# Thinned semaphore waits in the attention hand-off and the expert FFN loop, with the FFN residual add moved from GpSimd to VectorE

A Trainium2 kernel in raw Bass, reviewed for correctness before it was run.

## The reference

~~~python
import numpy as np
import jax
import jax.numpy as jnp
def _softmax(x, axis=-1):
    return jax.nn.softmax(x, axis=axis)
def _gelu(x):
    return jax.nn.gelu(x, approximate=True)
def _silu(x):
    return jax.nn.silu(x)
def _sigmoid(x):
    return jax.nn.sigmoid(x)
def _layernorm(x, axis=-1, eps=1e-05):
    m = jnp.mean(x, axis=axis, keepdims=True)
    v = jnp.var(x, axis=axis, keepdims=True)
    return (x - m) / jnp.sqrt(v + eps)
def _scatter_add(tgt, idx, src, axis=0):
    return tgt.at[idx].add(src)
def _segment_sum(src, seg, n):
    return jax.ops.segment_sum(src, seg, n)
kernel_name = 'mk_adaln_d2_jaxref_r8_3ee3b4'
def setup_inputs(seed: int=0):
    np.random.seed(seed)
    _w = jnp.asarray
    def _L0_attn_setup():
        import math
        import jax, jax.numpy as jnp
        import numpy as np
        B, N, D, H = (8, 128, 256, 16)
        d = D // H
        key = jax.random.key(seed)
        ks = jax.random.split(key, 4)
        scale = 1.0 / math.sqrt(D)
        x = jax.random.normal(ks[0], (B, N, D), dtype=jnp.float32)
        Wq = jax.random.normal(ks[1], (D, D), dtype=jnp.float32) * scale
        Wk = jax.random.normal(ks[2], (D, D), dtype=jnp.float32) * scale
        Wv = jax.random.normal(ks[3], (D, D), dtype=jnp.float32) * scale
        bq = jnp.zeros((D,), dtype=jnp.float32)
        bk = jnp.zeros((D,), dtype=jnp.float32)
        bv = jnp.zeros((D,), dtype=jnp.float32)
        return {'x': x, 'Wq': Wq, 'bq': bq, 'Wk': Wk, 'bk': bk, 'Wv': Wv, 'bv': bv}
    _L0_attn_in = _L0_attn_setup()
    def _L0_ffn_setup():
        import jax, jax.numpy as jnp
        import numpy as np
        B, S, H, I, E, TOP_K, NS = (2, 256, 256, 176, 8, 2, 2)
        SI = I * NS
        INIT = 0.02
        key = jax.random.key(seed)
        ks = jax.random.split(key, 9)
        f32 = jnp.float32
        return {'hidden_states': jax.random.normal(ks[0], (B, S, H), f32), 'router_w': jax.random.normal(ks[1], (E, H), f32) * INIT, 'gate_w': jax.random.normal(ks[2], (E, H, I), f32) * INIT, 'up_w': jax.random.normal(ks[3], (E, H, I), f32) * INIT, 'down_w': jax.random.normal(ks[4], (E, I, H), f32) * INIT, 's_gate_w': jax.random.normal(ks[5], (H, SI), f32) * INIT, 's_gate_b': jnp.zeros((SI,), f32), 's_up_w': jax.random.normal(ks[6], (H, SI), f32) * INIT, 's_up_b': jnp.zeros((SI,), f32), 's_down_w': jax.random.normal(ks[7], (SI, H), f32) * INIT, 's_down_b': jnp.zeros((H,), f32)}
    _L0_ffn_in = _L0_ffn_setup()
    _L0_c = _w((lambda *s: np.random.randn(*s).astype(np.float32) * 0.05)(1, 256))
    _L0_wmod = _w((lambda *s: np.random.randn(*s).astype(np.float32) * 0.05)(256, 6 * 256) * 256 ** (-0.5))
    def _L1_attn_setup():
        import jax, jax.numpy as jnp
        import numpy as np
        import math
        D = 32
        N = 256
        B = 8
        N_PLUS_1 = 256
        key = jax.random.key(seed)
        k1, k2, k3, k4, k5 = jax.random.split(key, 5)
        scale = 1.0 / math.sqrt(D)
        return {'Z_in': jax.random.normal(k1, (B, D + 1, N), dtype=jnp.float32), 'A_l': jax.random.normal(k2, (D, D), dtype=jnp.float32) * scale, 'r_l': jax.random.normal(k3, (1,), dtype=jnp.float32), 'B_l': jax.random.normal(k4, (D, D), dtype=jnp.float32) * scale, 'C_l': jax.random.normal(k5, (D, D), dtype=jnp.float32) * scale}
    _L1_attn_in = _L1_attn_setup()
    def _L1_ffn_setup():
        import jax, jax.numpy as jnp
        import numpy as np
        def binarize_weight(w):
            alpha = jnp.mean(jnp.abs(w), axis=tuple(range(1, w.ndim)), keepdims=True)
            bw = jnp.where(w >= 0, 1.0, -1.0) * alpha
            return jax.lax.stop_gradient(bw - w) + w
        key = jax.random.key(seed)
        k1, k2, k3 = jax.random.split(key, 3)
        in_features, out_features = (256, 256)
        x = jax.random.normal(k1, (8, 256, in_features), dtype=jnp.float32)
        std = np.sqrt(2.0 / out_features).astype(np.float32)
        weight = jax.random.normal(k2, (out_features, in_features), dtype=jnp.float32) * std
        bias = jax.random.normal(k3, (out_features,), dtype=jnp.float32) * 0.01
        return {'x': x, 'weight': weight, 'bias': bias}
    _L1_ffn_in = _L1_ffn_setup()
    _L1_c = _w((lambda *s: np.random.randn(*s).astype(np.float32) * 0.05)(1, 256))
    _L1_wmod = _w((lambda *s: np.random.randn(*s).astype(np.float32) * 0.05)(256, 6 * 256) * 256 ** (-0.5))
    _d = {'L0_attn_x': _L0_attn_in['x'], 'L0_attn_Wq': _L0_attn_in['Wq'], 'L0_attn_bq': _L0_attn_in['bq'], 'L0_attn_Wk': _L0_attn_in['Wk'], 'L0_attn_bk': _L0_attn_in['bk'], 'L0_attn_Wv': _L0_attn_in['Wv'], 'L0_attn_bv': _L0_attn_in['bv'], 'L0_ffn_router_w': _L0_ffn_in['router_w'], 'L0_ffn_gate_w': _L0_ffn_in['gate_w'], 'L0_ffn_up_w': _L0_ffn_in['up_w'], 'L0_ffn_down_w': _L0_ffn_in['down_w'], 'L0_ffn_s_gate_w': _L0_ffn_in['s_gate_w'], 'L0_ffn_s_gate_b': _L0_ffn_in['s_gate_b'], 'L0_ffn_s_up_w': _L0_ffn_in['s_up_w'], 'L0_ffn_s_up_b': _L0_ffn_in['s_up_b'], 'L0_ffn_s_down_w': _L0_ffn_in['s_down_w'], 'L0_ffn_s_down_b': _L0_ffn_in['s_down_b'], 'L0_c': _L0_c, 'L0_wmod': _L0_wmod, 'L1_attn_A_l': _L1_attn_in['A_l'], 'L1_attn_r_l': _L1_attn_in['r_l'], 'L1_attn_B_l': _L1_attn_in['B_l'], 'L1_attn_C_l': _L1_attn_in['C_l'], 'L1_ffn_weight': _L1_ffn_in['weight'], 'L1_ffn_bias': _L1_ffn_in['bias'], 'L1_c': _L1_c, 'L1_wmod': _L1_wmod}
    _x0 = _d['L0_attn_x']
    _d['L0_attn_x'] = jax.random.normal(jax.random.fold_in(jax.random.key(seed), 1), (1, 2048, 256), dtype=_x0.dtype)
    del _x0
    return _d
def reference(L0_attn_x, L0_attn_Wq, L0_attn_bq, L0_attn_Wk, L0_attn_bk, L0_attn_Wv, L0_attn_bv, L0_ffn_router_w, L0_ffn_gate_w, L0_ffn_up_w, L0_ffn_down_w, L0_ffn_s_gate_w, L0_ffn_s_gate_b, L0_ffn_s_up_w, L0_ffn_s_up_b, L0_ffn_s_down_w, L0_ffn_s_down_b, L0_c, L0_wmod, L1_attn_A_l, L1_attn_r_l, L1_attn_B_l, L1_attn_C_l, L1_ffn_weight, L1_ffn_bias, L1_c, L1_wmod):
    def _L0_attn_ref(x, Wq, bq, Wk, bk, Wv, bv):
        import math
        import jax, jax.numpy as jnp
        import numpy as np
        B, N, D, H = (8, 128, 256, 16)
        d = D // H
        Bn, Nn, Dn = x.shape
        q = (x @ Wq + bq).reshape(Bn, Nn, H, d)
        k = (x @ Wk + bk).reshape(Bn, Nn, H, d)
        v = (x @ Wv + bv).reshape(Bn, Nn, H, d)
        scores = jnp.einsum('bnhd,bmhd->bnmh', q, k) / math.sqrt(d)
        att = jax.nn.softmax(scores, axis=2)
        attval = jnp.einsum('bnmh,bmhd->bnhd', att, v).reshape(Bn, Nn, Dn)
        return attval + x
    def _L0_ffn_ref(hidden_states, router_w, gate_w, up_w, down_w, s_gate_w, s_gate_b, s_up_w, s_up_b, s_down_w, s_down_b):
        import jax, jax.numpy as jnp
        import numpy as np
        B, S, H, I, E, TOP_K, NS = (2, 256, 256, 176, 8, 2, 2)
        SI = I * NS
        INIT = 0.02
        b, s, h = hidden_states.shape
        x = hidden_states.reshape(-1, h)
        T = x.shape[0]
        num_experts = router_w.shape[0]
        logits = x @ router_w.T
        probs = jax.nn.softmax(logits.astype(jnp.float32), axis=-1)
        topk_w, topk_idx = jax.lax.top_k(probs, TOP_K)
        topk_w = topk_w / jnp.sum(topk_w, axis=-1, keepdims=True)
        combine = jnp.zeros((T, num_experts), probs.dtype)
        combine = combine.at[jnp.arange(T)[:, None], topk_idx].add(topk_w)
        def expert_step(acc, ws):
            gw, uw, dw, ce = ws
            out = jax.nn.silu(x @ gw) * (x @ uw) @ dw
            return (acc + ce[:, None].astype(out.dtype) * out, None)
        moe_out, _ = jax.lax.scan(expert_step, jnp.zeros_like(x), (gate_w, up_w, down_w, combine.T))
        shared = jax.nn.silu(x @ s_gate_w + s_gate_b) * (x @ s_up_w + s_up_b) @ s_down_w + s_down_b
        return (moe_out + shared).reshape(b, s, h)
    def _L1_attn_ref(Z_in, A_l, r_l, B_l, C_l):
        import jax, jax.numpy as jnp
        import numpy as np
        import math
        D = 32
        N = 256
        B = 8
        N_PLUS_1 = 256
        X = Z_in[:, :D, :]
        Y = Z_in[:, D:, :]
        U = jnp.einsum('ij,bjn->bin', B_l, X)
        W = jnp.einsum('ij,bjn->bin', C_l, X)
        scores = jnp.einsum('bdn,bdm->bnm', U, W)
        att = jax.nn.relu(scores)
        att = att.at[:, N_PLUS_1 - 1, N_PLUS_1 - 1].set(0.0)
        X_att = jnp.einsum('bdn,bnm->bdm', X, att)
        X_out = X + jnp.einsum('ij,bjm->bim', A_l, X_att)
        Y_out = Y + r_l * jnp.einsum('bdn,bnm->bdm', Y, att)
        return jnp.concatenate([X_out, Y_out], axis=1)
    def _L1_ffn_ref(x, weight, bias):
        import jax, jax.numpy as jnp
        import numpy as np
        def binarize_weight(w):
            alpha = jnp.mean(jnp.abs(w), axis=tuple(range(1, w.ndim)), keepdims=True)
            bw = jnp.where(w >= 0, 1.0, -1.0) * alpha
            return jax.lax.stop_gradient(bw - w) + w
        bw = binarize_weight(weight)
        return jnp.einsum('bsi,oi->bso', x, bw) + bias
    x = L0_attn_x
    mod = (_silu(L0_c) @ L0_wmod).reshape(L0_c.shape[0], 6, 1, -1)
    sa, ca, ga, sb, cb, gb = (mod[:, 0], mod[:, 1], mod[:, 2], mod[:, 3], mod[:, 4], mod[:, 5])
    ga = (2 * (ga >= 0) - 1) * jnp.maximum(jnp.abs(ga), 0.25)
    gb = (2 * (gb >= 0) - 1) * jnp.maximum(jnp.abs(gb), 0.25)
    h = _layernorm(x, axis=-1) * (1 + ca) + sa
    x = x + ga * _L0_attn_ref(h, L0_attn_Wq, L0_attn_bq, L0_attn_Wk, L0_attn_bk, L0_attn_Wv, L0_attn_bv)
    h = _layernorm(x, axis=-1) * (1 + cb) + sb
    x = x + gb * _L0_ffn_ref(h, L0_ffn_router_w, L0_ffn_gate_w, L0_ffn_up_w, L0_ffn_down_w, L0_ffn_s_gate_w, L0_ffn_s_gate_b, L0_ffn_s_up_w, L0_ffn_s_up_b, L0_ffn_s_down_w, L0_ffn_s_down_b)
    mod = (_silu(L1_c) @ L1_wmod).reshape(L1_c.shape[0], 6, 1, -1)
    sa, ca, ga, sb, cb, gb = (mod[:, 0], mod[:, 1], mod[:, 2], mod[:, 3], mod[:, 4], mod[:, 5])
    ga = (2 * (ga >= 0) - 1) * jnp.maximum(jnp.abs(ga), 0.25)
    gb = (2 * (gb >= 0) - 1) * jnp.maximum(jnp.abs(gb), 0.25)
    h = _layernorm(x, axis=-1) * (1 + ca) + sa
    x = x + ga * _L1_attn_ref(h, L1_attn_A_l, L1_attn_r_l, L1_attn_B_l, L1_attn_C_l)
    h = _layernorm(x, axis=-1) * (1 + cb) + sb
    x = x + gb * _L1_ffn_ref(h, L1_ffn_weight, L1_ffn_bias)
    return x
_drawn_inputs = setup_inputs
def setup_inputs(seed=0):
    import zlib
    import numpy as np
    out = dict(_drawn_inputs(seed))
    spreads = {'L0_attn_bq': (0.0, 0.8),
     'L0_attn_bk': (0.0, 2.0),
     'L0_attn_bv': (0.0, 0.1),
     'L0_ffn_s_gate_b': (0.0, 0.8),
     'L0_ffn_s_up_b': (0.0, 0.8),
     'L0_ffn_s_down_b': (0.0, 0.431)}
    factors = {'L0_ffn_router_w': 8.0,
     'L0_ffn_gate_w': 8.0,
     'L0_ffn_up_w': 8.0,
     'L0_ffn_down_w': 8.0,
     'L0_ffn_s_gate_w': 6.185,
     'L0_ffn_s_up_w': 6.212,
     'L0_ffn_s_down_w': 6.019,
     'L1_ffn_weight': 3.994,
     'L1_ffn_bias': 200.0}
    for name, (base, spread) in spreads.items():
        noise = np.random.default_rng([zlib.crc32(name.encode()), seed]).standard_normal(out[name].shape)
        drawn = base * np.exp(spread * noise) if base else spread * noise
        out[name] = jnp.asarray(drawn.astype(out[name].dtype))
    for name, factor in factors.items():
        out[name] = (out[name] * factor).astype(out[name].dtype)
    return out
~~~

## The kernel before

This version passed the check below.

Parts that the change does not touch are left out, as marked.

~~~python
import struct
from contextlib import ExitStack
import concourse.bass as bass
import numpy as np
from concourse import mybir
F32 = mybir.dt.float32
BF16 = mybir.dt.bfloat16
ALU = mybir.AluOpType
ACT = mybir.ActivationFunctionType
AX = mybir.AxisListType
P = 128
T, D = 2048, 256
KT = D // P
NT = T // P
CH = 512
NC = T // CH
TPC = CH // P
H, DH = 16, 16
G = 4
NG = H // G
NU = NC * NG
MT = T // P
BLK = 6
KR = BLK * DH
NM = 3
Q_PART = (0, 0, 1, 0, 2, 1)
K_PART = (0, 1, 0, 2, 0, 1)
VW = 32
E, I, SI = 8, 176, 352
IE = E * I // P
IA = E * I + SI
NI = -(-IA // P)
LAST = IA - (NI - 1) * P
DX = 32
EPS = 1e-5
LEAD = 4
MI = G * TPC
def build(nc, x_in, wq, bq, wk, bk, wv, bv, routerT, gate_w, up_w, down_w, sg_w, sg_b, su_w, su_b,
# ... lines 39 to 52 left out
    with ctx:
# ... lines 54 to 59 left out
        GCA, GSA, GA, GB = range(4)
# ... lines 61 to 120 left out
        RGA = 4
# ... lines 122 to 135 left out
        ps = ctx.enter_context(nc.psum_tensor("ps", [P, 8, CH], F32))
        names = {}
        def sem(name):
            names[name] = ctx.enter_context(nc.semaphore(name))
# ... lines 140 to 172 left out
        kd = nc.dram_tensor("k_parts", (3, D, T), BF16, kind="Internal").ap()
        qd = nc.dram_tensor("q_parts", (3, D, T), BF16, kind="Internal").ap()
# ... lines 175 to 179 left out
        def _(sp):
# ... lines 181 to 223 left out
            sp.wait_ge(qd_out, 16 * KT * NC)
            sp.wait_ge(nm_s, 1)
            store_max(0)
            sp.wait_ge(nm_in, 16 * NM)
            for v in range(2, G):
                load_q(v, 0)
                sp.wait_ge(q_in, 16 * BLK * (v + 1))
                sp.wait_ge(nm_s, v)
                store_max(v - 1)
                sp.wait_ge(nm_in, 16 * NM * v)
            for v in range(G, NU):
# ... lines 235 to 237 left out
                sp.wait_ge(q_in, 16 * BLK * (v + 1))
                sp.wait_ge(nm_s, v)
                store_max((v - 1) % NG)
                sp.wait_ge(nm_in, 16 * NM * v)
            sp.wait_ge(nm_s, NU)
            store_max(NG - 1)
            sp.wait_ge(sc_ps, G * MT * (NU - 3))
            sp.dma_start(wg_sb[:, :, 0:E * I].rearrange("p k (e i) -> p k e i", e=E)[:, 0],
                         gate_w.rearrange("e (k p) i -> k p e i", p=P)[0]).then_inc(ffw_in[0], 16)
            sp.dma_start(wg_sb[:, :, 0:E * I].rearrange("p k (e i) -> p k e i", e=E)[:, 1],
                         gate_w.rearrange("e (k p) i -> k p e i", p=P)[1]).then_inc(ffw_in[0], 16)
            sp.dma_start(wg_sb[:, :, E * I:IA], sg_w.rearrange("(k p) i -> p k i", p=P)).then_inc(ffw_in[0], 16)
            sp.wait_ge(sc_ps, G * MT * (NU - 2))
            sp.dma_start(wu_sb[:, :, 0:E * I].rearrange("p k (e i) -> p k e i", e=E)[:, 0],
                         up_w.rearrange("e (k p) i -> k p e i", p=P)[0]).then_inc(ffw_in[1], 16)
            sp.dma_start(wu_sb[:, :, 0:E * I].rearrange("p k (e i) -> p k e i", e=E)[:, 1],
                         up_w.rearrange("e (k p) i -> k p e i", p=P)[1]).then_inc(ffw_in[1], 16)
            sp.dma_start(wu_sb[:, :, E * I:IA], su_w.rearrange("(k p) i -> p k i", p=P)).then_inc(ffw_in[1], 16)
            sp.wait_ge(sc_ps, G * MT * (NU - 1))
            sp.dma_start(wd_sb[:, 0:IE, :], down_w.rearrange("e i d -> (e i) d").rearrange("(t p) d -> p t d", p=P)
                         ).then_inc(ffw_in[2], 16)
            sp.dma_start(wd_sb[:, IE:NI - 1, :], sd_w[0:(NI - 1 - IE) * P, :].rearrange("(t p) d -> p t d", p=P)
                         ).then_inc(ffw_in[2], 16)
            sp.dma_start(wd_sb[0:LAST, NI - 1, :], sd_w[(NI - 1 - IE) * P:SI, :]).then_inc(ffw_in[2], 16)
            sp.wait_ge(pv_s, MT * NU)
            sp.dma_start(wmod_sb[:], wmod1.rearrange("(k p) n -> p k n", p=P)).then_inc(mod1_in, 16)
            sp.wait_ge(att_s, NU)
            sp.dma_start(sdb_row[:], sd_b.unsqueeze(0).to_broadcast([P, D])).then_inc(l1_in, 16)
            sp.dma_start(b1_row[:], b1.unsqueeze(0).to_broadcast([P, D])).then_inc(l1_in, 16)
# ... lines 267 to 272 left out
        def _(pe):
# ... lines 274 to 338 left out
            def max_row(v, n_pairs):
                pe.wait_ge(nmx_s, v + 1)
                pe.wait_ge(mx_read, n_pairs)
                nc.tensor.transpose(ps[0:MI, 2, 0:P], nmx[:], ident[:]).then_inc(nmT_ps, 1)
            def unit(u, g, ahead, first=False):
                pe.wait_ge(nm_in, (u + 1) * (16 * NM))
                for t in range(MT):
# ... lines 346 to 367 left out
                    if t == 3 and not first:
# ... lines 369 to 371 left out
                        for j in range(TPC):
                            last = nc.tensor.transpose(ps[:, 0, P * j:P * (j + 1)], o_sb[:, P * j:P * (j + 1)], ident[:])
                        last.then_inc(oT_ps, 1)
                    if t == 13 and ahead >= 1:
                        max_row(u + 1, (u + 2) * (2 * MI) + (4 if ahead >= 2 else 0))
# ... lines 377 to 396 left out
            for i in range(LEAD):
                for p in range(2):
                    if i == 0 and p == 1:
                        pe.wait_ge(nmT_s, 1)
                    maxima(1, i, p, 2 * MI + 2 * i + p)
# ... lines 402 to 409 left out
            for g in range(1, NG):
                unit(NU - NG + g, g, min(2, NG - 1 - g))
            pe.wait_ge(p_s, NU * G * MT)
            weigh(NG - 1, MT - 1)
            pe.wait_ge(o_s, NU)
            pe.wait_ge(oT_s, NU - 1)
            for j in range(TPC):
                last = nc.tensor.transpose(ps[:, 0, P * j:P * (j + 1)], o_sb[:, P * j:P * (j + 1)], ident[:])
            last.then_inc(oT_ps, 1)
            pe.wait_ge(mod1_in, 16)
            pe.wait_ge(cb_ready, 2)
            modulation(1)
            pe.wait_ge(oT_s, NU)
            for c in range(NC):
                transposes(1, c)
            pe.wait_ge(hT_s, KT * ln(2, 0))
            for t in range(NT):
                for k in range(KT):
                    last = nc.tensor.matmul(ps[:, 2, E * t:E * (t + 1)], hT[:, k, P * t:P * (t + 1)], rw[:, k, :],
# ... lines 429 to 434 left out
                for j in range(TPC):
                    last = nc.tensor.transpose(ps[0:E, c % 2, P * j:P * (j + 1)], lg[:, TPC * c + j, :], ident[:])
                last.then_inc(ce_ps, 1)
            pe.wait_ge(ceT_s, NC)
            pe.wait_ge(sel_s, 1)
            for n, count in enumerate((48, 48, 48)):
                pe.wait_ge(ffw_in[n], count)
            pe.wait_ge(mrow_ready, 2)
            with pe.Fori(0, NC) as c:
                def down(it):
                    rows = P if it < NI - 1 else LAST
                    pe.wait_ge(hid_s, c * NI + it + 1)
                    if it == 0:
                        pe.wait_ge(y_read, c)
                    for j in range(TPC):
                        last = nc.tensor.matmul(ps[:, 6 + j // 2, D * (j % 2):D * (j % 2 + 1)],
                                                hid[0:rows, it % 2, P * j:P * (j + 1)], wd_sb[0:rows, it, :],
                                                start=it == 0 and j % 2 == 0, stop=it == NI - 1, skip_group_check=True)
                    last.then_inc(hid_used, 1)
                for it in range(NI):
                    rows = P if it < NI - 1 else LAST
                    pe.wait_ge(hid_s, c * NI + max(it - 1, 0))
                    for w, b in ((wg_sb, 0), (wu_sb, 2)):
                        for k in range(KT):
                            last = nc.tensor.matmul(ps[0:rows, b + it % 2, :], w[:, k, P * it:P * it + rows],
                                                    hT[:, k, bass.ts(c, CH)], start=k == 0, stop=k == KT - 1)
                    last.then_inc(gu_ps, 1)
                    if it < IE:
                        if it == 0:
                            pe.wait_ge(hid_s, c * NI)
                        nc.tensor.matmul(ps[:, 4 + it % 2, :], sel[:, P * it:P * (it + 1)], ceT[:, bass.ts(c, CH)],
                                         start=True, stop=True).then_inc(cb_ps, 1)
                    if it >= 1:
                        down(it - 1)
                down(NI - 1)
            pe.wait_ge(y_s, NT)
            pe.wait_ge(y_read, NC)
            transposes(2, 0)
            pe.wait_ge(ux_s, 1)
            for n, w in enumerate((BT_sb, CT_sb)):
                last = nc.tensor.matmul(ps[0:DX, 2, D * n:D * (n + 1)], w[:], ux[:], start=True, stop=True)
            last.then_inc(uw_ps, 1)
            for c in range(1, NC):
                transposes(2, c)
            pe.wait_ge(uw_s, 1)
            for n in range(KT):
                last = nc.tensor.matmul(ps[:, 3, D * n:D * (n + 1)], uu[:, P * n:P * (n + 1)], ww[:], start=True, stop=True)
            last.then_inc(s1_ps, 1)
# ... lines 483 to 489 left out
            pe.wait_ge(hT_s, KT * ln(3, 0))
            for t in range(NT):
                if t >= 2:
                    pe.wait_ge(za_read, t - 1)
# ... lines 494 to 500 left out
            def feed(c):
                pe.wait_ge(hT_s, KT * (ln(3, c) + 1))
                for j in range(TPC):
                    t = TPC * c + j
                    if t >= 2:
                        pe.wait_ge(f_read, t - 1)
                    else:
                        pe.wait_ge(uw_s, 1)
                        pe.wait_ge(relu_s, 1)
                    for k in range(KT):
                        last = nc.tensor.matmul(ps[:, 2 + t % 2, 0:D], hT[:, k, P * t:P * (t + 1)], bwT[:, k, :],
# ... lines 512 to 520 left out
        def _(act):
# ... lines 522 to 527 left out
            for dst, src in small:
                act.dma_start(dst, src, allow_slow_non_contiguous=True).then_inc(small_in, 16)
            act.wait_ge(bias0, 1)
            n_small = len(small)
            for b_sb, b in ((bg, sg_b), (bu, su_b)):
                act.dma_start(b_sb[:, IE:NI - 1], b[0:(NI - 1 - IE) * P].rearrange("(t p) -> p t", p=P),
                              allow_slow_non_contiguous=True).then_inc(small_in, 16)
                act.dma_start(b_sb[0:LAST, NI - 1:NI], b[(NI - 1 - IE) * P:SI].unsqueeze(1)).then_inc(small_in, 16)
            act.wait_ge(mod_in, 32)
            act.wait_ge(small_in, 16 * (n_small + 4))
            for n in range(2):
                last = nc.scalar.activation(c_sil[n][:], c_col[n][:], ACT.Silu)
# ... lines 540 to 546 left out
            def modulate(n, c):
                q = ln(n, c)
                first = 0 if n % 2 == 0 else 6
                for ft in range(KT):
                    act.wait_ge(tr_ps, KT * q + ft + 1)
# ... lines 552 to 569 left out
                    proj(KT * (c - 1) + ft, bk_col, ft)
            for ft in range(KT):
                proj(KT * (NC - 1) + ft, bk_col, ft)
            for c in range(NC):
                for ft in range(KT):
                    proj(KT * NC + KT * c + ft, bq_col, ft)
            def max_rows(v):
                act.wait_ge(nmT_ps, v + 1)
                act.wait_ge(nm_s, v)
                nc.scalar.activation(nm32[:], ps[0:MI, 2, 0:P], ACT.Copy).then_inc(nmT_s, 1)
            def leave_output(u):
                act.wait_ge(pv_s, (u + 1) * MT)
                act.wait_ge(oT_ps, u)
                nc.scalar.activation(o_sb[:], ps[:, 7, :], ACT.Copy).then_inc(o_s, 1)
            def leave_transposed(u):
                act.wait_ge(oT_ps, u + 1)
                act.wait_ge(att_s, u)
                nc.scalar.activation(o_tm[:].rearrange("p j k w -> p (j k w)"), ps[:, 0, :], ACT.Copy).then_inc(oT_s, 1)
            def unit(u, first, ahead):
                for t in range(MT):
                    if t == 1 and not first:
                        leave_output(u - 1)
                    if t == 4 and not first:
                        leave_transposed(u - 1)
                    if t == 14 and ahead >= 1:
                        max_rows(u + 1)
                    for k in range(G):
                        act.wait_ge(sc_ps, u * (G * MT) + G * t + k + 1)
                        if k == 0 and not (first and t < 2):
                            act.wait_ge(pv_s, u * MT + t - 1)
                        nc.scalar.activation(prob[:, t % 2, k, :], ps[:, 4 + k % 3, :], ACT.Exp,
# ... lines 601 to 603 left out
            unit(0, True, 2)
            with act.Fori(1, NU - 2) as u:
                unit(u, False, 2)
            unit(NU - 2, False, 1)
            unit(NU - 1, False, 0)
            leave_output(NU - 1)
            leave_transposed(NU - 1)
            for c in range(NC):
                deviation(1, c)
                if c == 0:
                    act.wait_ge(mcol_ready, 1)
                modulate(1, c)
            act.wait_ge(rt, 2)
            nc.scalar.activation(pr[:], lg[:], ACT.Exp).then_inc(exp_s, 1)
            with act.Fori(0, NC) as c:
                for it in range(NI):
                    rows = P if it < NI - 1 else LAST
                    act.wait_ge(gu_ps, c * NI + it + 1)
                    act.wait_ge(hid_s, c * NI + max(it - 1, 0))
                    nc.scalar.activation(sig[0:rows, it % 2, :], ps[0:rows, it % 2, :], ACT.Silu,
                                         bias=bg[0:rows, it:it + 1]).then_inc(sig_s, 1)
            for c in range(NC):
                deviation(2, c)
                modulate(2, c)
            act.wait_ge(s1_ps, 1)
            nc.scalar.activation(att[:].rearrange("p k m -> p (k m)"), ps[:, 3, :], ACT.Relu).then_inc(relu_s, 1)
            for c in range(NC):
                deviation(3, c)
                modulate(3, c)
        @block.vector
        def _(dve):
            steps = [0]
            def then(ins):
                steps[0] += 1
                ins.then_inc(rows_step, 1)
                dve.wait_ge(rows_step, steps[0])
            dve.wait_ge(small_in, 0)
            for b_sb in (bg, bu):
                last = nc.vector.memset(b_sb[:], 0.0)
            last.then_inc(bias0, 1)
            def statistics(n, c):
                q = ln(n, c)
                if q >= 1:
                    dve.wait_ge(var_s, TPC * q)
                for j in range(TPC):
                    nc.vector.bn_stats(bn_st[:, j, :], x[:, TPC * c + j, :]).then_inc(bn_s, 1)
                dve.wait_ge(bn_s, TPC * (q + 1))
                for j in range(TPC):
                    nc.vector.bn_aggr(mvs[n][:, TPC * c + j, :], bn_st[:, j, :]).then_inc(var_s, 1)
# ... lines 653 to 667 left out
            def columns(n):
                dve.wait_ge(mcol_ps, n + 1)
                then(nc.vector.tensor_copy(mcol[n][:], ps[:, 7, 0:12]))
                for a in (2, 8):
                    last = nc.vector.tensor_scalar(mcol[n][:, a:a + 2], mcol[n][:, a:a + 2], 1.0, None, ALU.add)
                last.then_inc(mcol_ready, 1)
            def gate_row(dst, src, tmp):
                then(nc.vector.tensor_scalar(tmp, src, 0.0, 2.0, ALU.is_ge, ALU.mult))
                then(nc.vector.scalar_tensor_tensor(dst, src, -1.0, src, ALU.mult, ALU.max))
                then(nc.vector.tensor_scalar(dst, dst, 0.25, None, ALU.max))
                then(nc.vector.scalar_tensor_tensor(dst, tmp, -1.0, dst, ALU.add, ALU.mult))
            def modulation_rows(n, rows):
                dve.wait_ge(mrow_ps, n + 1)
                for j in range(3):
                    ins = nc.vector.tensor_copy(mrow[:, 2 * j:2 * j + 2, :].rearrange("p a d -> p (a d)"), ps[:, 4 + j, :])
                    if j < 2:
                        ins
                then(ins)
                gate_row(rows[:, GA, :], mrow[:, 2, :], rows[:, GCA, :])
                gate_row(rows[:, GB, :], mrow[:, 5, :], rows[:, GCA, :])
                then(nc.vector.scalar_tensor_tensor(rows[:, GCA, :], mrow[:, 1, :], 1.0, rows[:, GA, :], ALU.add, ALU.mult))
                then(nc.vector.tensor_tensor(rows[:, GSA, :], mrow[:, 0, :], rows[:, GA, :], ALU.mult))
            def split(i, parts, ft, c):
                b, cols = i % 2, slice(CH * c, CH * (c + 1))
                dve.wait_ge(q32_s, i + 1)
                nc.vector.tensor_copy(parts[:, ft, 0, cols], q32[:, b, :]).then_inc(hi_s, 1)
                dve.wait_ge(hi_s, i + 1)
                nc.vector.tensor_tensor(res[:, b, :], q32[:, b, :], parts[:, ft, 0, cols], ALU.subtract).then_inc(r_s, 1)
                dve.wait_ge(r_s, i + 1)
# ... lines 697 to 725 left out
            for i in range(MT // 2):
                dve.wait_ge(v_ps, i + 1)
                nc.vector.tensor_tensor(vp[:, 2 * i:2 * i + 2, :, 0:DH],
                                        ps[:, 4 + i % 2, :].rearrange("p (j h d) -> p j h d", j=2, h=H),
                                        bv_row[:].rearrange("p (h d) -> p h d", h=H).unsqueeze(1).to_broadcast([P, 2, H, DH]),
                                        ALU.add).then_inc(v_s, 1)
            def reduce_pair(i, p, n):
                dve.wait_ge(mx_ps, n + 1)
                nc.vector.tensor_reduce(mxp[:, i, p:p + 1], ps[:, 2 * p:2 * p + 2, :], AX.XY, ALU.max).then_inc(mx_read, 1)
            def negative_max(v):
                dve.wait_ge(mx_read, (v + 1) * (2 * MI))
                dve.wait_ge(nmT_ps, v)
                nc.vector.tensor_reduce(nmx[:], mxp[:], AX.X, ALU.max, negate=True).then_inc(nmx_s, 1)
            def invert_sums(u):
                dve.wait_ge(oT_s, u + 1)
                dve.wait_ge(att_s, u)
                nc.vector.reciprocal(rec[:], o_tm[:, :, :, DH]).then_inc(rec_s, 1)
            def unit(u, first, ahead):
                for t in range(MT):
                    i = (t + LEAD) % MI
                    v = u + 1 if t + LEAD < MI else u + 2
                    run = (t + LEAD < MI and ahead >= 1) or (t + LEAD >= MI and ahead >= 2)
                    if run:
                        for p in range(2):
                            if i == 0 and p == 0:
                                dve.wait_ge(nmx_s, v)
                            reduce_pair(i, p, v * (2 * MI) + 2 * i + p)
                    if t + LEAD == MI - 1 and ahead >= 1:
                        negative_max(u + 1)
                    if t == 5 and not first:
                        invert_sums(u - 1)
            for i in range(MI):
# ... lines 758 to 764 left out
            unit(0, True, 2)
            with dve.Fori(1, NU - 2) as u:
                unit(u, False, 2)
            unit(NU - 2, False, 1)
            unit(NU - 1, False, 0)
            invert_sums(NU - 1)
            dve.wait_ge(pv_s, MT * NU)
            broadcast_c(1)
            dve.wait_ge(att_s, NU)
            columns(1)
            modulation_rows(1, rows1)
            then(nc.vector.tensor_scalar(rows1[:, RGA, :], rows1[:, GA, :], r_col[:, 0:1], None, ALU.mult))
            dve.wait_ge(l1_in, 48)
            nc.vector.tensor_tensor(gsd[:], sdb_row[:], rows0[:, GB, :], ALU.mult)
# ... lines 779 to 782 left out
            dve.wait_ge(lg_ps, 1)
            then(nc.vector.tensor_reduce(r16[:], ps[:, 2, 0:NT * E].rearrange("p (t e) -> p t e", e=E), AX.X, ALU.max))
            rt_n = [0]
            def rt_then(ins):
                rt_n[0] += 1
                ins.then_inc(rt, 1)
                dve.wait_ge(rt, rt_n[0])
            rt_then(nc.vector.tensor_copy(lg[:], ps[:, 2, 0:NT * E].rearrange("p (t e) -> p t e", e=E)))
            rt_then(nc.vector.tensor_tensor(lg[:], lg[:], r16[:].unsqueeze(2).to_broadcast([P, NT, E]), ALU.subtract))
            dve.wait_ge(exp_s, 1)
            rt_then(nc.vector.tensor_reduce(r16[:], pr[:], AX.X, ALU.add))
            rt_then(nc.vector.reciprocal(r16b[:], r16[:]))
            rt_then(nc.vector.tensor_tensor(pr[:], pr[:], r16b[:].unsqueeze(2).to_broadcast([P, NT, E]), ALU.mult))
            other = pr[:].unsqueeze(2).to_broadcast([P, NT, E, E])
            own = pr[:].unsqueeze(3).to_broadcast([P, NT, E, E])
            nc.vector.tensor_tensor(cmp1[:], other, own, ALU.is_gt)
            rt_then(nc.vector.tensor_tensor(cmp2[:], other, own, ALU.is_equal))
            dve.wait_ge(sel_s, 1)
            rt_then(nc.vector.tensor_tensor(cmp2[:], cmp2[:], tri[:].unsqueeze(1).to_broadcast([P, NT, E, E]), ALU.mult))
            rt_then(nc.vector.tensor_tensor(cmp1[:], cmp1[:], cmp2[:], ALU.add))
            rt_then(nc.vector.tensor_reduce(rank[:], cmp1[:], AX.X, ALU.add))
            rt_then(nc.vector.scalar_tensor_tensor(lg[:], rank[:], 2.0, pr[:], ALU.is_lt, ALU.mult))
            rt_then(nc.vector.tensor_reduce(r16[:], lg[:], AX.X, ALU.add))
            rt_then(nc.vector.reciprocal(r16b[:], r16[:]))
            nc.vector.tensor_tensor(lg[:], lg[:], r16b[:].unsqueeze(2).to_broadcast([P, NT, E]), ALU.mult).then_inc(ce_s, 1)
            for c in range(NC):
                dve.wait_ge(ce_ps, c + 1)
                nc.vector.tensor_copy(ceT[:, CH * c:CH * (c + 1)], ps[0:E, c % 2, :]).then_inc(ceT_s, 1)
            with dve.Fori(0, NC) as c:
                for it in range(NI):
                    rows = P if it < NI - 1 else LAST
                    dve.wait_ge(sig_s, c * NI + it + 1)
                    up, sg, hd = ps[0:rows, 2 + it % 2, :], sig[0:rows, it % 2, :], hid[0:rows, it % 2, :]
                    if it < IE:
                        dve.wait_ge(hid_s, c * NI + max(it - 1, 0))
                        nc.vector.scalar_tensor_tensor(tmul[:, it % 2, :], up, bu[:, it:it + 1], sg, ALU.add, ALU.mult).then_inc(t_s, 1)
                        dve.wait_ge(t_s, c * IE + it + 1)
                        dve.wait_ge(cb_ps, c * IE + it + 1)
                        dve.wait_ge(hid_used, c * NI + max(it - 1, 0))
                        nc.vector.tensor_tensor(hd, ps[:, 4 + it % 2, :], tmul[:, it % 2, :], ALU.mult).then_inc(hid_s, 1)
                    else:
                        dve.wait_ge(hid_used, c * NI + it - 1)
                        nc.vector.scalar_tensor_tensor(hd, up, bu[0:rows, it:it + 1], sg, ALU.add, ALU.mult).then_inc(hid_s, 1)
                dve.wait_ge(hid_used, (c + 1) * NI)
                dve.wait_ge(y_s, c * TPC)
                gb = rows0[:, GB, :].unsqueeze(1).to_broadcast([P, TPC, D])
                nc.vector.tensor_tensor(yt[:], ps[:, 6:8, :].rearrange("p b (j d) -> p (b j) d", j=2), gb,
                                        ALU.mult).then_inc(y_read, 1)
            for c in range(NC):
                dve.wait_ge(y_s, TPC * (c + 1))
                statistics(2, c)
                if c >= 2:
                    dve.wait_ge(res1_s, TPC * (c - 1))
                normalise(2, c)
                if c == 0:
                    dve.wait_ge(xh_s, TPC * (ln(2, 0) + 1))
                    then(nc.vector.scalar_tensor_tensor(ux[:], mrow[0:DX, 1, :], 1.0, xh[0:DX, 0, 0, :], ALU.add, ALU.mult))
                    nc.vector.tensor_tensor(ux[:], ux[:], mrow[0:DX, 0, :], ALU.add).then_inc(ux_s, 1)
            dve.wait_ge(uw_ps, 1)
            nc.vector.tensor_copy(uu[:], ps[0:DX, 2, 0:D])
            nc.vector.tensor_copy(ww[:], ps[0:DX, 2, D:2 * D]).then_inc(uw_s, 1)
            then(nc.vector.tensor_reduce(alpha[:], w1_sb[:], AX.X, ALU.add, apply_absolute_value=True))
            then(nc.vector.tensor_scalar(alpha[:], alpha[:], 1.0 / D, None, ALU.mult))
            then(nc.vector.tensor_scalar(bw[:], w1_sb[:], 0.0, 2.0, ALU.is_ge, ALU.mult))
            for k in range(KT):
                ins = nc.vector.tensor_scalar(bw[:, k, :], bw[:, k, :], -1.0, alpha[:, k:k + 1], ALU.add, ALU.mult)
            then(ins)
            then(nc.vector.tensor_tensor(bw[:], bw[:], w1_sb[:], ALU.subtract))
            nc.vector.tensor_tensor(bw[:], bw[:], w1_sb[:], ALU.add).then_inc(bw_s, 1)
            dve.wait_ge(bwT_ps, 1)
            nc.vector.tensor_copy(bwT[:].rearrange("p k o -> p (k o)"), ps[:, 4, :]).then_inc(bwT_s, 1)
            dve.wait_ge(res1_s, NT)
            for t in range(NT):
                b = ps[:, 5 + t % 2, 0:D]
                dve.wait_ge(za_ps, t + 1)
                if t >= 2:
                    dve.wait_ge(za_s, t - 1)
                if t == 0:
# ... lines 861 to 865 left out
                    dve.wait_ge(axa_s, 1)
                else:
                    nc.vector.tensor_tensor(yt2[:, t % 2, :], b, rows1[:, RGA, :], ALU.mult).then_inc(za_read, 1)
                dve.wait_ge(za_read, t + 1)
                nc.vector.tensor_tensor(x[:, t, :], x[:, t, :], yt2[:, t % 2, :], ALU.add).then_inc(za_s, 1)
            def add_feed(c):
                for t in range(TPC * c, TPC * (c + 1)):
# ... lines 873 to 877 left out
                    dve.wait_ge(f_read, t + 1)
                    nc.vector.tensor_tensor(x[:, t, :], x[:, t, :], yt2[:, t % 2, :], ALU.add).then_inc(f_s, 1)
            for c in range(NC):
                dve.wait_ge(za_s, TPC * (c + 1))
# ... lines 882 to 885 left out
            add_feed(NC - 1)
        @block.gpsimd
        def _(pool):
            setup = [0]
            def then(ins):
                setup[0] += 1
                ins.then_inc(res_step, 1)
                pool.wait_ge(res_step, setup[0])
            nc.gpsimd.memset(eps[:], EPS)
# ... lines 895 to 898 left out
            one_pair = struct.unpack("<f", struct.pack("<I", 0x3F803F80))[0]
            nc.gpsimd.memset(kst[KR:KR + NM].rearrange("p h t -> p (h t)").bitcast(F32), one_pair).then_inc(kst_one, 1)
            pool.wait_ge(kst_one, 1)
            pool.wait_ge(proj_ps, 2 * KT * NC)
            pool.wait_ge(mrow_ready, 1)
            nc.gpsimd.memset(vp[:, :, :, DH + 1:VW], 0.0)
            nc.gpsimd.memset(vp[:, :, :, DH], 1.0).then_inc(vconst, 1)
            pool.wait_ge(vconst, 1)
            def split_max(v):
                pool.wait_ge(nmT_s, v + 1)
                pool.wait_ge(nm_in, v * (16 * NM))
                nc.gpsimd.tensor_copy(nmp[:, 0, :], nm32[:]).then_inc(nm_step, 1)
                pool.wait_ge(nm_step, v * 3 + 1)
                nc.gpsimd.tensor_tensor(nmr[:], nm32[:], nmp[:, 0, :], ALU.subtract).then_inc(nm_step, 1)
                pool.wait_ge(nm_step, v * 3 + 2)
                nc.gpsimd.tensor_copy(nmp[:, 1, :], nmr[:]).then_inc(nm_step, 1)
                pool.wait_ge(nm_step, v * 3 + 3)
                nc.gpsimd.tensor_tensor(nmp[:, 2, :], nmr[:], nmp[:, 1, :], ALU.subtract).then_inc(nm_s, 1)
            def residual(lo, hi):
                for t in range(lo, hi):
                    then(nc.gpsimd.tensor_scalar(xt[:], x[:, t, :], mvs[0][:, t, 0:1], rss[0][:, t:t + 1],
                                                 ALU.subtract, ALU.mult))
                    then(nc.gpsimd.tensor_tensor(xt[:], xt[:], rows0[:, GCA, :], ALU.mult))
                    then(nc.gpsimd.tensor_tensor(xt[:], xt[:], rows0[:, GSA, :], ALU.add))
                    then(nc.gpsimd.tensor_tensor(x[:, t, :], x[:, t, :], xt[:], ALU.add))
            def add_attention(u, c, g):
                pool.wait_ge(rec_s, u + 1)
                nc.gpsimd.tensor_tensor(att_u[:], o_tm[:, :, :, 0:DH], rec[:].unsqueeze(3).to_broadcast([P, TPC, G, DH]),
                                        ALU.mult).then_inc(att_step, 1)
                pool.wait_ge(att_step, u * 2 + 1)
                w = G * DH
                flat = att_u[:].rearrange("p j k d -> p j (k d)")
                nc.gpsimd.tensor_tensor(flat, flat, rows0[:, GA, w * g:w * (g + 1)].unsqueeze(1).to_broadcast([P, TPC, w]),
                                        ALU.mult).then_inc(att_step, 1)
                pool.wait_ge(att_step, u * 2 + 2)
                dst = x[:, c * TPC:(c + 1) * TPC, w * g:w * (g + 1)]
                nc.gpsimd.tensor_tensor(dst, dst, flat, ALU.add).then_inc(att_s, 1)
            split_max(0)
            pool.wait_ge(nm_s, 1)
            pool.wait_ge(split_s, KT * NC)
            pool.wait_ge(kd_out, 16 * KT * NC)
            residual(0, NT // 2)
            split_max(1)
            pool.wait_ge(nm_s, 2)
            residual(NT // 2, NT)
            for u in range(NU):
                add_attention(u, u // NG, u % NG)
                pool.wait_ge(att_s, u + 1)
                if u + 2 < NU:
                    split_max(u + 2)
                    pool.wait_ge(nm_s, u + 3)
            pool.wait_ge(qd_out, 16 * KT * NC)
            then(nc.gpsimd.memset(tri[:], 1.0))
            then(nc.gpsimd.memset(sel[:], 1.0))
            then(nc.gpsimd.affine_select(tri[:], tri[:], [[1, E], [-1, E]], ALU.is_gt, 0.0, base=0, channel_multiplier=0))
            then(nc.gpsimd.affine_select(sel[:], sel[:], [[1, E * I]], ALU.is_ge, 0.0, base=0, channel_multiplier=-I))
            nc.gpsimd.affine_select(sel[:], sel[:], [[-1, E * I]], ALU.is_ge, 0.0, base=I - 1,
                                    channel_multiplier=I).then_inc(sel_s, 1)
            pool.wait_ge(mrow_ready, 2)
            pool.wait_ge(xh_s, TPC * ln(2, 0))
            for t in range(NT):
                nc.gpsimd.tensor_tensor(x[:, t, :], x[:, t, :], gsd[:], ALU.add).then_inc(xsd_s, 1)
            pool.wait_ge(xsd_s, NT)
            for c in range(NC):
                pool.wait_ge(y_read, c + 1)
                for j in range(TPC):
                    t = TPC * c + j
                    nc.gpsimd.tensor_tensor(x[:, t, :], x[:, t, :], yt[:, j, :], ALU.add).then_inc(y_s, 1)
            n0 = 0
            for t in range(NT):
                q = ln(2, 0) * TPC + t
                pool.wait_ge(xh_s, q + 1)
                if t >= 1:
                    pool.wait_ge(res1_s, t)
                xh_t = xh[:, (t // TPC) % 2, t % TPC, :]
                nc.gpsimd.tensor_tensor(xt[:], xh_t, rows1[:, GCA, :], ALU.mult).then_inc(res1_step, 1)
                pool.wait_ge(res1_step, 2 * t + 1)
                nc.gpsimd.tensor_tensor(xt[:], xt[:], rows1[:, GSA, :], ALU.add).then_inc(res1_step, 1)
                pool.wait_ge(res1_step, 2 * t + 2)
                nc.gpsimd.tensor_tensor(x[:, t, :], x[:, t, :], xt[:], ALU.add).then_inc(res1_s, 1)
                if t == TPC - 1:
                    pool.wait_ge(relu_s, 1) if False else None
            pool.wait_ge(relu_s, 1)
            nc.gpsimd.affine_select(att[:, KT - 1, :], att[:, KT - 1, :], [[1, D]], ALU.not_equal, 0.0,
                                    base=-((P - 1) * D + D - 1), channel_multiplier=D).then_inc(att_z, 1)
            for t in range(NT):
                pool.wait_ge(xh_s, TPC * ln(3, 0) + t + 1)
                nc.gpsimd.tensor_tensor(x[:, t, :], x[:, t, :], gb1[:], ALU.add).then_inc(xb_s, 1)
    return nc
def kernel(L0_attn_x, L0_attn_Wq, L0_attn_bq, L0_attn_Wk, L0_attn_bk, L0_attn_Wv, L0_attn_bv, L0_ffn_router_w,
           L0_ffn_gate_w, L0_ffn_up_w, L0_ffn_down_w, L0_ffn_s_gate_w, L0_ffn_s_gate_b, L0_ffn_s_up_w,
           L0_ffn_s_up_b, L0_ffn_s_down_w, L0_ffn_s_down_b, L0_c, L0_wmod, L1_attn_A_l, L1_attn_r_l, L1_attn_B_l,
           L1_attn_C_l, L1_ffn_weight, L1_ffn_bias, L1_c, L1_wmod):
    import concourse.bacc as bacc
    from concourse.bass_utils import run_bass_kernel_spmd
    laid = [("x", np.asarray(L0_attn_x).reshape(T, D)),
# ... lines 995 to 1000 left out
            ("b1", L1_ffn_bias), ("c1", L1_c), ("wmod1", L1_wmod)]
    nc = bacc.Bacc("TRN2", target_bir_lowering=False, num_devices=1)
    arrays, args = {}, []
    for name, a in laid:
        arrays[name] = np.ascontiguousarray(a)
        args.append(nc.dram_tensor(name, arrays[name].shape, F32, kind="ExternalInput").ap())
    args.append(nc.dram_tensor("out", (T, D), F32, kind="ExternalOutput").ap())
# ... lines 1008 to 1011 left out
~~~

## The change

The change removes waits that other waits already imply, on PE, ACT and DVE, in the attention output path and in the expert FFN loop. It also moves the addition of the gated FFN output into `x` from sixteen GpSimd instructions to one VectorE instruction per 512-token chunk, placed directly after the multiply that produces `yt`. `y_s` therefore counts chunks instead of token tiles, and DVE waits once on `xsd_s` so that the shared bias is already in `x`. The arithmetic and its order stay the same.

~~~diff
--- before.py
+++ after.py
@@ -443,32 +443,29 @@
             with pe.Fori(0, NC) as c:
                 def down(it):
                     rows = P if it < NI - 1 else LAST
                     pe.wait_ge(hid_s, c * NI + it + 1)
-                    if it == 0:
-                        pe.wait_ge(y_read, c)
                     for j in range(TPC):
                         last = nc.tensor.matmul(ps[:, 6 + j // 2, D * (j % 2):D * (j % 2 + 1)],
                                                 hid[0:rows, it % 2, P * j:P * (j + 1)], wd_sb[0:rows, it, :],
                                                 start=it == 0 and j % 2 == 0, stop=it == NI - 1, skip_group_check=True)
                     last.then_inc(hid_used, 1)
                 for it in range(NI):
                     rows = P if it < NI - 1 else LAST
-                    pe.wait_ge(hid_s, c * NI + max(it - 1, 0))
+                    if it >= 2:
+                        pe.wait_ge(hid_s, c * NI + it - 1)
                     for w, b in ((wg_sb, 0), (wu_sb, 2)):
                         for k in range(KT):
                             last = nc.tensor.matmul(ps[0:rows, b + it % 2, :], w[:, k, P * it:P * it + rows],
                                                     hT[:, k, bass.ts(c, CH)], start=k == 0, stop=k == KT - 1)
                     last.then_inc(gu_ps, 1)
                     if it < IE:
-                        if it == 0:
-                            pe.wait_ge(hid_s, c * NI)
                         nc.tensor.matmul(ps[:, 4 + it % 2, :], sel[:, P * it:P * (it + 1)], ceT[:, bass.ts(c, CH)],
                                          start=True, stop=True).then_inc(cb_ps, 1)
                     if it >= 1:
                         down(it - 1)
                 down(NI - 1)
-            pe.wait_ge(y_s, NT)
+            pe.wait_ge(y_s, NC)
             pe.wait_ge(y_read, NC)
             transposes(2, 0)
             pe.wait_ge(ux_s, 1)
             for n, w in enumerate((BT_sb, CT_sb)):
@@ -578,13 +575,15 @@
                 act.wait_ge(nm_s, v)
                 nc.scalar.activation(nm32[:], ps[0:MI, 2, 0:P], ACT.Copy).then_inc(nmT_s, 1)
             def leave_output(u):
                 act.wait_ge(pv_s, (u + 1) * MT)
-                act.wait_ge(oT_ps, u)
                 nc.scalar.activation(o_sb[:], ps[:, 7, :], ACT.Copy).then_inc(o_s, 1)
             def leave_transposed(u):
                 act.wait_ge(oT_ps, u + 1)
-                act.wait_ge(att_s, u)
+                if isinstance(u, int) and u == NU - 1:
+                    act.wait_ge(att_s, u)
+                else:
+                    act.wait_ge(nm_s, u + 2)
                 nc.scalar.activation(o_tm[:].rearrange("p j k w -> p (j k w)"), ps[:, 0, :], ACT.Copy).then_inc(oT_s, 1)
             def unit(u, first, ahead):
                 for t in range(MT):
                     if t == 1 and not first:
@@ -618,9 +617,10 @@
             with act.Fori(0, NC) as c:
                 for it in range(NI):
                     rows = P if it < NI - 1 else LAST
                     act.wait_ge(gu_ps, c * NI + it + 1)
-                    act.wait_ge(hid_s, c * NI + max(it - 1, 0))
+                    if it >= 2:
+                        act.wait_ge(hid_s, c * NI + it - 1)
                     nc.scalar.activation(sig[0:rows, it % 2, :], ps[0:rows, it % 2, :], ACT.Silu,
                                          bias=bg[0:rows, it:it + 1]).then_inc(sig_s, 1)
             for c in range(NC):
                 deviation(2, c)
@@ -636,9 +636,8 @@
             def then(ins):
                 steps[0] += 1
                 ins.then_inc(rows_step, 1)
                 dve.wait_ge(rows_step, steps[0])
-            dve.wait_ge(small_in, 0)
             for b_sb in (bg, bu):
                 last = nc.vector.memset(b_sb[:], 0.0)
             last.then_inc(bias0, 1)
             def statistics(n, c):
@@ -679,10 +678,8 @@
             def modulation_rows(n, rows):
                 dve.wait_ge(mrow_ps, n + 1)
                 for j in range(3):
                     ins = nc.vector.tensor_copy(mrow[:, 2 * j:2 * j + 2, :].rearrange("p a d -> p (a d)"), ps[:, 4 + j, :])
-                    if j < 2:
-                        ins
                 then(ins)
                 gate_row(rows[:, GA, :], mrow[:, 2, :], rows[:, GCA, :])
                 gate_row(rows[:, GB, :], mrow[:, 5, :], rows[:, GCA, :])
                 then(nc.vector.scalar_tensor_tensor(rows[:, GCA, :], mrow[:, 1, :], 1.0, rows[:, GA, :], ALU.add, ALU.mult))
@@ -737,9 +734,8 @@
                 dve.wait_ge(nmT_ps, v)
                 nc.vector.tensor_reduce(nmx[:], mxp[:], AX.X, ALU.max, negate=True).then_inc(nmx_s, 1)
             def invert_sums(u):
                 dve.wait_ge(oT_s, u + 1)
-                dve.wait_ge(att_s, u)
                 nc.vector.reciprocal(rec[:], o_tm[:, :, :, DH]).then_inc(rec_s, 1)
             def unit(u, first, ahead):
                 for t in range(MT):
                     i = (t + LEAD) % MI
@@ -807,30 +803,35 @@
             nc.vector.tensor_tensor(lg[:], lg[:], r16b[:].unsqueeze(2).to_broadcast([P, NT, E]), ALU.mult).then_inc(ce_s, 1)
             for c in range(NC):
                 dve.wait_ge(ce_ps, c + 1)
                 nc.vector.tensor_copy(ceT[:, CH * c:CH * (c + 1)], ps[0:E, c % 2, :]).then_inc(ceT_s, 1)
+            dve.wait_ge(xsd_s, NT)
             with dve.Fori(0, NC) as c:
                 for it in range(NI):
                     rows = P if it < NI - 1 else LAST
                     dve.wait_ge(sig_s, c * NI + it + 1)
                     up, sg, hd = ps[0:rows, 2 + it % 2, :], sig[0:rows, it % 2, :], hid[0:rows, it % 2, :]
                     if it < IE:
-                        dve.wait_ge(hid_s, c * NI + max(it - 1, 0))
+                        if it >= 2:
+                            dve.wait_ge(hid_s, c * NI + it - 1)
                         nc.vector.scalar_tensor_tensor(tmul[:, it % 2, :], up, bu[:, it:it + 1], sg, ALU.add, ALU.mult).then_inc(t_s, 1)
                         dve.wait_ge(t_s, c * IE + it + 1)
                         dve.wait_ge(cb_ps, c * IE + it + 1)
-                        dve.wait_ge(hid_used, c * NI + max(it - 1, 0))
+                        if it >= 2:
+                            dve.wait_ge(hid_used, c * NI + it - 1)
                         nc.vector.tensor_tensor(hd, ps[:, 4 + it % 2, :], tmul[:, it % 2, :], ALU.mult).then_inc(hid_s, 1)
                     else:
                         dve.wait_ge(hid_used, c * NI + it - 1)
                         nc.vector.scalar_tensor_tensor(hd, up, bu[0:rows, it:it + 1], sg, ALU.add, ALU.mult).then_inc(hid_s, 1)
                 dve.wait_ge(hid_used, (c + 1) * NI)
-                dve.wait_ge(y_s, c * TPC)
                 gb = rows0[:, GB, :].unsqueeze(1).to_broadcast([P, TPC, D])
                 nc.vector.tensor_tensor(yt[:], ps[:, 6:8, :].rearrange("p b (j d) -> p (b j) d", j=2), gb,
                                         ALU.mult).then_inc(y_read, 1)
-            for c in range(NC):
-                dve.wait_ge(y_s, TPC * (c + 1))
+                dve.wait_ge(y_read, c + 1)
+                x_c = x[:, bass.ds(c * TPC, TPC), :]
+                nc.vector.tensor_tensor(x_c, x_c, yt[:], ALU.add).then_inc(y_s, 1)
+            for c in range(NC):
+                dve.wait_ge(y_s, c + 1)
                 statistics(2, c)
                 if c >= 2:
                     dve.wait_ge(res1_s, TPC * (c - 1))
                 normalise(2, c)
@@ -958,14 +959,8 @@
             pool.wait_ge(xh_s, TPC * ln(2, 0))
             for t in range(NT):
                 nc.gpsimd.tensor_tensor(x[:, t, :], x[:, t, :], gsd[:], ALU.add).then_inc(xsd_s, 1)
             pool.wait_ge(xsd_s, NT)
-            for c in range(NC):
-                pool.wait_ge(y_read, c + 1)
-                for j in range(TPC):
-                    t = TPC * c + j
-                    nc.gpsimd.tensor_tensor(x[:, t, :], x[:, t, :], yt[:, j, :], ALU.add).then_inc(y_s, 1)
-            n0 = 0
             for t in range(NT):
                 q = ln(2, 0) * TPC + t
                 pool.wait_ge(xh_s, q + 1)
                 if t >= 1:
@@ -975,10 +970,8 @@
                 pool.wait_ge(res1_step, 2 * t + 1)
                 nc.gpsimd.tensor_tensor(xt[:], xt[:], rows1[:, GSA, :], ALU.add).then_inc(res1_step, 1)
                 pool.wait_ge(res1_step, 2 * t + 2)
                 nc.gpsimd.tensor_tensor(x[:, t, :], x[:, t, :], xt[:], ALU.add).then_inc(res1_s, 1)
-                if t == TPC - 1:
-                    pool.wait_ge(relu_s, 1) if False else None
             pool.wait_ge(relu_s, 1)
             nc.gpsimd.affine_select(att[:, KT - 1, :], att[:, KT - 1, :], [[1, D]], ALU.not_equal, 0.0,
                                     base=-((P - 1) * D + D - 1), channel_multiplier=D).then_inc(att_z, 1)
             for t in range(NT):
~~~

## The check

The check is the build for the chip, then a run in the instruction-level simulator with its race detector on. The run must end, and the outputs must be finite and agree with the reference within bounds. The ways it can end:

A. it passes
B. a data race: two accesses to the same memory (SBUF, PSUM or DRAM) that nothing orders, a PSUM bank conflict among them
C. a semaphore race: a wait that different increments can meet, or an increment or clear that is not ordered with a wait and can change what the wait sees
D. deadlock or hang: instructions wait on each other for ever, whether the build finds the cycle, the simulator stops, or the run times out
E. NaN or inf turns up in an output or on the way
F. wrong values: finite, but they differ from the reference by more than the check allows
G. a read of memory that was never written or still holds another tile's data, or an access out of bounds
H. the build refuses the kernel: no space, an operand or instruction that the hardware rules do not allow, or a check of the builder such as low-precision accumulation
I. the chip stops the program with an error

## The review, before the run

Constants: `IA` = 1760, so `NI` = 14, `LAST` = 96 and `IE` = 11. `NC` = 4, `TPC` = 4, `NU` = 16.

**Moved add, least trusted place.** Three points need an order.
- Read after write on `yt`: `dve.wait_ge(y_read, c + 1)` stands between the multiply and the add.
- Overwrite of `yt` in trip c+1 while the add of trip c may still read it: the old `y_s` wait is gone. Before the next multiply, DVE passes `dve.wait_ge(t_s, c * IE + it + 1)` on instructions issued after the add, so the add is finished. The routing code already relies on this: `cmp1` has no increment and is covered by the wait on the later `cmp2`.
- `x` itself: GpSimd's bias adds end before `dve.wait_ge(xsd_s, NT)`. GpSimd next touches `x` after `xh_s` of layer norm 2, which DVE produces after `dve.wait_ge(y_s, c + 1)`.

The `xsd_s` wait cannot deadlock. GpSimd needs only `sel`, `mrow_ready` 2 and `xh_s` of the earlier norms, all before DVE's loop.

`bass.ds(c * TPC, TPC)` gives [P, 4, 256], matching `yt`. The in-place operand is the same pattern, and both SBUF inputs are whole-partition tensors.

**Counts of `y_s`.** One increment per trip gives 4. The visible waits are `c + 1` up to 4 on DVE and `NC` on PE. No old multiple of `TPC` is left in the shown code.

**PSUM banks 6 and 7.** `down(0)` lost `y_read`. It still waits `hid_s >= c*14 + 1`, which DVE produces only after passing `y_read >= c` in the previous trip. The overwrite is therefore ordered after the read.

**Banks 0 to 5 at `it` 0 and 1.** The last matmuls of trip c-1 are in `down(13)`, which waits `hid_s >= c*14`. That covers DVE's reads of banks 2 to 5. It also covers ACT's reads of banks 0 and 1, through `sig_s`. For c = 0 the removed waits were for zero.

**`sig`.** ACT at `it` 0 and 1 waits `gu_ps`, which PE increments after that same `hid_s` wait. DVE's reads of the previous trip are done.

**`hid` and `tmul`.** Each trip ends with `dve.wait_ge(hid_used, (c + 1) * NI)`. All hidden tiles are consumed, and every `tmul` read of that trip finished before its `hid_s`. For `it >= 2` the old values are kept.

**`o_sb`.** `leave_output(k)` needs `oT_ps >= k`. `leave_transposed(k - 1)` ran earlier on ACT and waited for exactly that. For k = 0 the requirement is empty.

**`o_tm`.** `leave_transposed(u)` now waits `nm_s >= u + 2`, which `split_max(u + 1)` raises. For u >= 1, GpSimd issues it after `add_attention(u - 1)` and `pool.wait_ge(att_s, u)`. At u = 0 there is no earlier reader. The last such split is `split_max(15)`, which serves u = 14. For u = 15 the code keeps `att_s`. In the `Fori`, u is not an int and takes the `nm_s` branch, as it should.

No new stall: the scores of unit u+1 already need `nm_in`, which follows `nm_s >= u + 2`.

**`rec`.** `invert_sums(u)` waits `oT_s >= u + 1`. ACT raised it after the GpSimd chain above, so the `rec` read of unit u-1 is over.

**The rest.** `dve.wait_ge(small_in, 0)`, the bare `ins`, `n0` and the `if False` line had no effect. The bias, FFN output and residual are added to `x` in the same order in fp32, so numerics do not move. No new buffer or unwritten read appears.

What remains is a left-out use of `y_s` or a builder objection to the dynamic slice on DVE. PE already uses `bass.ts(c, CH)` in the same kind of loop.

Chances: A 0.90, B 0.04, C 0.01, D 0.02, E 0.003, F 0.007, G 0.005, H 0.01, I 0.005.

Forecast: A

## The result

The version passed the check.

## Which parts matter

Each of these was run through the same check:

- the change without its part at lines 586 to 640 (from `act.wait_ge(att_s, u)`) of the kernel before: passed the check
- the change without its part at lines 817 to 827 (from `dve.wait_ge(hid_s, c * NI + max(it - 1, 0))`) of the kernel before: deadlocked ("DeadlockException: Deadlock detected! / simulate(): machine quiescent with 44 timeline(s) still parked — deadlock: /   core 0 I-3495: parked on DeviceAcquire { device: Engine { engine: PE, component: WAIT_STAGE }, role: OTHER, parts: DeviceParts { mask: 65535, mode: 0 } }")
- the change without its part at lines 831 to 980 (from `for c in range(NC):`) of the kernel before: failed with a data race ("RaceCondition: Single-core race (core 0) / WRITE(yt_111) without proper synchronization with prior op READ(yt_111) which is Pool instruction #209, but this WRITE is only synchronized with Pool instructions through #208. / Prior Instruction I-6618 :  PL TensorTensor wait:S[y_read]>=1 out=[dt.float32@x_49_set:[[4096, 128], [1, 256]]] in=[dt.float32@x_49_set:[[4096, 128], [1, 256]], dt.float32@yt_111_set:[[1024, 128], [1, 256]]] op=AluOpType.add  update:S[y_s]++1")

## Why

The version passes because each order that a dropped wait gave either asked for nothing, is still given by another wait, or, for `y_s`, has moved with the add onto DVE. The counts of `y_s` also move together at all their printed users.

**Moved add and `y_s`.** DVE is now the only engine that raises `y_s`, once per trip, four in all. The waits `dve.wait_ge(y_s, c + 1)` and `pe.wait_ge(y_s, NC)` match that.

The run that kept the old lines 817 to 827 deadlocked, and the count explains it. Among the kept lines is `dve.wait_ge(y_s, c * TPC)`. In code order that waiter stands first in a trip, and the add that ends in `.then_inc(y_s, 1)` stands after it on the same engine. In trip 0 the wait asks for 0. In trip 1 it asks for 4, and only trip 0's single increment exists. DVE then waits for its own later instructions. The tool message names only a parked PE instruction, so this account rests on counting.

**`yt`.** The multiply and add are ordered by `dve.wait_ge(y_read, c + 1)`. The next trip's multiply comes after many DVE instructions whose `t_s` increments DVE itself awaits.

The run that kept the old lines 831 to 980 put the adds back on GpSimd without the removed `y_s` wait. It raced: a write of `yt_111` against a Pool TensorTensor that reads it and waits `y_read` >= 1. The write was ordered only through Pool #208, while the reader is #209. So dropping the `y_s` wait depends on the add having moved to DVE. The two edits are safe only as a pair.

**`x`.** `dve.wait_ge(xsd_s, NT)` puts the add after GpSimd's sixteen bias adds. Without it, nothing in the printed lines orders the two engines on `x` in that loop. Not run.

**Banks 6 and 7.** `down(0)` lost its `y_read` wait but keeps `pe.wait_ge(hid_s, c * NI + it + 1)`. DVE produces that hidden tile after it passed `dve.wait_ge(y_read, c + 1)` in the trip before, where that wait asks for what is c in the present trip. Putting the matmuls of `down(0)` ahead of that `hid_s` wait would expose the banks (not run).

**Banks 0 to 5, `sig`, `hid`.** `down(13)` of one trip waits `hid_s` = 14(c + 1). The first matmuls of the next trip follow it on PE, and `gu_ps` carries the order to ACT. `dve.wait_ge(hid_used, (c + 1) * NI)` frees both `hid` slots. For `it >= 2` the old values stay.

**`o_tm` and `rec`.** `act.wait_ge(nm_s, u + 2)` needs `split_max(u + 1)`. For u >= 1, GpSimd issues that after `add_attention(u - 1)` and `pool.wait_ge(att_s, u)`. With `u + 1` it would cover only `add_attention(u - 2)`. At u = 15, `u + 2` would ask for 17 while `nm_s` ends at 16, so that unit keeps `att_s`. Neither slip was run. The run that kept the old lines 586 to 640, with `act.wait_ge(att_s, u)` among them, also passed. The swap is therefore not needed for correctness. `oT_s` carries the order to `rec` in both forms.

**`o_sb`.** `leave_transposed(k - 1)` waits `oT_ps` >= k on ACT before `leave_output(k)`.

**Not settled.** The PE waits, the `o_sb` wait and the new `xsd_s` wait were not left out one at a time. For these, the pass shows only that the whole is clean, and the reasons given come from the code.

## On a chip

No run on a chip is shown. The dependent DVE pair has an explicit `y_read` wait, which the Trainium skill's page "VectorE: DVE Perf Modes" asks for in a same-engine read after write, and the add's two inputs cover all partitions, so that page's hang rule for inputs in different quadrants does not reach it. Speed, including VectorE against GpSimd on the shared SBUF read interface, is left open.

## The review in hindsight

The forecast was right. The deciding step was treating the moved add as one unit. The review checked the read of `yt`, its overwrite in the next trip and the order on `x` separately, and gave each a line. It also recounted `y_s` as four and wrote "No old multiple of `TPC` is left in the shown code."

Two of the three runs with parts left out fail, at these two places: an old multiple of `TPC` kept on DVE deadlocks, and the reader of `yt` left on GpSimd without its wait races. For `o_tm` the review traced `nm_s` through GpSimd's program order and set apart u = 0 and u = 15.

One real gap is small. The review listed the removed `y_s` wait only as a protection that had gone. It did not say that the wait had to go, because in trip 1 it would have asked for 4 with one increment made.

## What to carry to other kernels

When work moves from one engine to another, check its semaphore and its waits together: a wait kept at the old unit can ask an engine for increments that only its own later instructions make. Before a wait that guarded a buffer against the old reader is dropped, check that this reader really left or is ordered by another chain, and how the new reader is ordered; here, with the reader back on the other engine and the wait gone, the buffer raced. For each dropped wait, name the remaining chain and count it at the first and last trip.
